# Rebalanced half-0 transposes, reordered prologue and batch schedule, and weight loads moved to the scalar queue in a five-engine cross-attention kernel

A Trainium2 kernel in raw Bass, reviewed for correctness before it was run.

## The reference

~~~python
import numpy as np
import jax
import jax.numpy as jnp
def _softmax(x, axis=-1):
    return jax.nn.softmax(x, axis=axis)
def _gelu(x):
    return jax.nn.gelu(x, approximate=True)
def _silu(x):
    return jax.nn.silu(x)
def _sigmoid(x):
    return jax.nn.sigmoid(x)
def _layernorm(x, axis=-1, eps=1e-05):
    m = jnp.mean(x, axis=axis, keepdims=True)
    v = jnp.var(x, axis=axis, keepdims=True)
    return (x - m) / jnp.sqrt(v + eps)
def _scatter_add(tgt, idx, src, axis=0):
    return tgt.at[idx].add(src)
def _segment_sum(src, seg, n):
    return jax.ops.segment_sum(src, seg, n)
kernel_name = 'mk_xattn_seq_d1_seqx_r2_d3dc25'
def setup_inputs(seed: int=0):
    np.random.seed(seed)
    _w = jnp.asarray
    def _rec_inputs():
        import jax
        import jax.numpy as jnp
        _rk = jax.random.key(seed)
        x = -0.0003929 + 0.9999 * jax.random.normal(jax.random.fold_in(_rk, 1), (8, 512, 1024), jnp.float32)
        _lenS = 512 - jax.random.randint(jax.random.fold_in(_rk, 7), (8,), 0, max(1, 512 // 4) + 1, jnp.int32)
        _lenS2 = 512 - jax.random.randint(jax.random.fold_in(_rk, 8), (8,), 0, max(1, 512 // 4) + 1, jnp.int32)
        _ctx_2048P = jax.random.normal(jax.random.fold_in(_rk, 11), (8, 16, 1024), jnp.float32)
        _ctx_2048c = jax.random.dirichlet(jax.random.fold_in(_rk, 511), 0.3 * jnp.ones((16,), jnp.float32), (8, 512))
        _ctx_2048t = jnp.einsum('bsk,bkd->bsd', _ctx_2048c, _ctx_2048P)
        _ctx_2048t = _ctx_2048t * jax.lax.rsqrt(jnp.mean(jnp.square(_ctx_2048t)) + 1e-12) * 0.953939
        ctx_2048 = 2.81802e-05 + 1.00001 * (_ctx_2048t + 0.3 * jax.random.normal(jax.random.fold_in(_rk, 611), (8, 512, 1024), jnp.float32))
        return (x, ctx_2048)
    x, ctx_2048 = _rec_inputs()
    def _L0_xattn_setup():
        import jax, jax.numpy as jnp
        import numpy as np
        B, C1, C2, N = (8, 512, 512, 1024)
        D = C2 // 8
        key = jax.random.key(seed)
        ks = jax.random.split(key, 8)
        s1 = 1.0 / np.sqrt(C1)
        s2 = 1.0 / np.sqrt(C2)
        return {'x1': jax.random.normal(ks[0], (B, C1, N), jnp.float32), 'x2': jax.random.normal(ks[1], (B, C2, N), jnp.float32), 'Wq': jax.random.uniform(ks[2], (D, C1), jnp.float32, -s1, s1), 'bq': jax.random.uniform(ks[3], (D,), jnp.float32, -s1, s1), 'Wk': jax.random.uniform(ks[4], (D, C2), jnp.float32, -s2, s2), 'bk': jax.random.uniform(ks[5], (D,), jnp.float32, -s2, s2), 'Wv': jax.random.uniform(ks[6], (C1, C2), jnp.float32, -s2, s2), 'bv': jax.random.uniform(ks[7], (C1,), jnp.float32, -s2, s2)}
    _L0_xattn_all = _L0_xattn_setup()
    _L0_xattn_in = {k: v for k, v in _L0_xattn_all.items() if k in ('Wq', 'bq', 'Wk', 'bk', 'Wv', 'bv')}
    del _L0_xattn_all
    return {'x': x, 'ctx_2048': ctx_2048, 'L0_xattn_Wq': _L0_xattn_in['Wq'], 'L0_xattn_bq': _L0_xattn_in['bq'], 'L0_xattn_Wk': _L0_xattn_in['Wk'], 'L0_xattn_bk': _L0_xattn_in['bk'], 'L0_xattn_Wv': _L0_xattn_in['Wv'], 'L0_xattn_bv': _L0_xattn_in['bv']}
def reference(x, ctx_2048, L0_xattn_Wq, L0_xattn_bq, L0_xattn_Wk, L0_xattn_bk, L0_xattn_Wv, L0_xattn_bv):
    import jax
    import jax.numpy as jnp
    def _L0_xattn_ref(x1, x2, Wq, bq, Wk, bk, Wv, bv):
        import jax, jax.numpy as jnp
        import numpy as np
        B, C1, C2, N = (8, 512, 512, 1024)
        D = C2 // 8
        q = jnp.einsum('bcn,dc->bnd', x1, Wq) + bq
        k = jnp.einsum('bcn,dc->bdn', x2, Wk) + bk[:, None]
        v = jnp.einsum('bcn,dc->bdn', x2, Wv) + bv[:, None]
        attn = jax.nn.softmax(jnp.einsum('bnd,bdm->bnm', q, k), axis=2)
        attn_out = jnp.einsum('bcm,bnm->bcn', v, attn)
        return attn_out + x1
    x = _L0_xattn_ref(x, ctx_2048, L0_xattn_Wq, L0_xattn_bq, L0_xattn_Wk, L0_xattn_bk, L0_xattn_Wv, L0_xattn_bv)
    return x
_drawn_inputs = setup_inputs
def setup_inputs(seed=0):
    import zlib
    import numpy as np
    out = dict(_drawn_inputs(seed))
    spreads = {}
    factors = {'L0_xattn_bq': 2.746, 'L0_xattn_bk': 8.0}
    for name, (base, spread) in spreads.items():
        noise = np.random.default_rng([zlib.crc32(name.encode()), seed]).standard_normal(out[name].shape)
        drawn = base * np.exp(spread * noise) if base else spread * noise
        out[name] = jnp.asarray(drawn.astype(out[name].dtype))
    for name, factor in factors.items():
        out[name] = (out[name] * factor).astype(out[name].dtype)
    return out
~~~

## The kernel before

This version passed the check below.

~~~python
from contextlib import ExitStack
import concourse.bass as bass
from concourse import mybir
F32 = mybir.dt.float32
F32R = mybir.dt.float32r
ACT = mybir.ActivationFunctionType
ALU = mybir.AluOpType
AX_X = mybir.AxisListType.X
B, C, N, D = 8, 512, 1024, 64
P = 128
KT = C // P
CT = C // P
MT = N // P
HALVES = 2
NH = N // HALVES
NT = NH // P
ST = HALVES * NT
OG = HALVES * CT
ACC = MT + OG
OUTS = 4
FREE = 2
def build(nc, x1_d, x2_d, wq_d, bq_d, wk_d, bk_d, wv_d, bv_d, out_d):
    with ExitStack() as ctx:
        def sb(name, shape, dt):
            return ctx.enter_context(nc.sbuf_tensor(name, shape, dt))
        def psum(name, shape):
            return ctx.enter_context(nc.psum_tensor(name, shape, F32))
        def sem(name):
            return ctx.enter_context(nc.semaphore(name))
        x1 = sb("x1", [P, 2 * KT * N], F32)
        x2 = sb("x2", [P, 2, N], F32)
        xs_hi = sb("xs_hi", [P, KT, N], F32R)
        xs_lo = sb("xs_lo", [P, KT, N], F32R)
        vt_hi = sb("vt_hi", [P, MT, C], F32R)
        vt_lo = sb("vt_lo", [P, MT, C], F32R)
        probs = sb("probs", [P, NT, N], F32)
        pt_hi = sb("pt_hi", [P, MT, NH], F32R)
        pt_lo = sb("pt_lo", [P, MT, NH], F32R)
        q_st = sb("q_st", [P, N], F32R)
        k_hh = sb("k_hh", [P, N], F32R)
        k_ll = sb("k_ll", [P, N], F32R)
        cross = sb("cross", [D, N], F32)
        full = sb("full", [D, N], F32)
        o_sb = sb("o_sb", [P, OUTS, NH], F32)
        wv_hi = sb("wv_hi", [P, KT, C], F32R)
        wv_lo = sb("wv_lo", [P, KT, C], F32R)
        wq_s = sb("wq_s", [P, KT, P], F32R)
        wk_s = sb("wk_s", [P, KT, P], F32R)
        ident = sb("ident", [P, P], F32)
        bias_q = sb("bias_q", [D, 1], F32)
        bias_k = sb("bias_k", [D, 1], F32)
        bias_v = sb("bias_v", [P, CT], F32)
        negmax = sb("negmax", [P, ST], F32)
        rowsum = sb("rowsum", [P, ST], F32)
        inv = sb("inv", [P, ST], F32)
        wv_raw = probs[:, 0:2, :].rearrange("p a (k c) -> p (a k) c", c=C)
        wq_raw = probs[:, 2, 0:KT * D].rearrange("p (k d) -> p k d", d=D)
        wk_raw = probs[:, 2, KT * D:2 * KT * D].rearrange("p (k d) -> p k d", d=D)
        x0_hi = pt_hi[:].rearrange("p (k a) n -> p k (a n)", k=KT)
        x0_lo = pt_lo[:].rearrange("p (k a) n -> p k (a n)", k=KT)
        acc_ps = psum("acc_ps", [P, 2, NH])
        s_ps = psum("s_ps", [P, 2, 2, NH])
        t_ps = psum("t_ps", [P, 2, NH])
        s_wk = sem("s_wk")
        s_wq = sem("s_wq")
        s_wv = [sem(f"s_wv_{k}") for k in range(KT)]
        s_x20 = [sem(f"s_x20_{k}") for k in range(KT)]
        s_x1 = [sem(f"s_x1_{k}") for k in range(KT)]
        s_x2 = [sem(f"s_x2_{i}") for i in range(2)]
        s_out = [sem(f"s_out_{i}") for i in range(OUTS)]
        s_id0 = sem("s_id0")
        s_id = sem("s_id")
        s_wkhi = sem("s_wkhi")
        s_wklo = sem("s_wklo")
        s_wqhi = sem("s_wqhi")
        s_wqlo = sem("s_wqlo")
        s_wvhi = sem("s_wvhi")
        s_wvlo = sem("s_wvlo")
        s_x1hi = sem("s_x1hi")
        s_x1lo_e = sem("s_x1lo_e")
        s_x1lo_o = sem("s_x1lo_o")
        s_x2hi = sem("s_x2hi")
        s_x2lo = sem("s_x2lo")
        s_q = sem("s_q")
        s_k = sem("s_k")
        s_qcross = sem("s_qcross")
        s_kcross = sem("s_kcross")
        s_qsum = sem("s_qsum")
        s_ksum = sem("s_ksum")
        s_qhi = sem("s_qhi")
        s_qlo = sem("s_qlo")
        s_khi = sem("s_khi")
        s_klo = sem("s_klo")
        s_s = sem("s_s")
        s_max = sem("s_max")
        s_exp = sem("s_exp")
        s_inv = sem("s_inv")
        s_norm = sem("s_norm")
        s_t = sem("s_t")
        s_thi = sem("s_thi")
        s_tlo = sem("s_tlo")
        s_v = sem("s_v")
        s_vhi = sem("s_vhi")
        s_o = sem("s_o")
        s_acc = sem("s_acc")
        block = ctx.enter_context(nc.Block())
        def x1_tile(b, k, lo=0, n=N):
            at = (b % 2) * (KT * N) + (k * N + lo)
            return x1[:, bass.ds(at, n)]
        def x2_raw0(k):
            return x1_tile(1, k)
        @block.sync
        def _(sp):
            def load_x2(b, k):
                sp.dma_start(x2[:, k % 2, :], x2_d[b, k * P:(k + 1) * P, :]).then_inc(s_x2[k % 2], 16)
            def store(b, h, c):
                g = h * CT + c
                sp.wait_ge(s_acc, b * ACC + FREE + MT + g + 1)
                sp.dma_start(out_d[b, c * P:(c + 1) * P, h * NH:(h + 1) * NH],
                             o_sb[:, g % OUTS, :]).then_inc(s_out[g % OUTS], 16)
            def batch(b, last):
                if not last:
                    nb = b + 1
                    sp.wait_ge(s_acc, b * ACC + FREE)
                    sp.wait_ge(s_x1hi, b * KT + KT)
                    sp.wait_ge(s_x2lo, b * KT + KT)
                    for k in range(KT):
                        sp.dma_start(x1_tile(nb, k),
                                     x1_d[nb, k * P:(k + 1) * P, :]).then_inc(s_x1[k], 16)
                    for k in range(2):
                        load_x2(nb, k)
                for h in range(HALVES):
                    for c in range(CT):
                        store(b, h, c)
                        if not last and h == 0 and c in (1, 2):
                            sp.wait_ge(s_x2lo, b * KT + KT + c)
                            load_x2(nb, 1 + c)
            sp.dma_start(wk_raw, wk_d.rearrange("(k p) d -> p k d", p=P)).then_inc(s_wk, 16)
            for k in range(KT):
                rows = slice(k * P, (k + 1) * P)
                sp.dma_start(x2_raw0(k), x2_d[0, rows, :]).then_inc(s_x20[k], 16)
                sp.dma_start(wv_raw[:, k, :], wv_d[rows, :]).then_inc(s_wv[k], 16)
                if k == 0:
                    sp.dma_start(bias_k[:], bk_d.rearrange("(d a) -> d a", a=1)).then_inc(s_wk, 16)
            for k in range(KT):
                sp.dma_start(x1_tile(0, k), x1_d[0, k * P:(k + 1) * P, :]).then_inc(s_x1[k], 16)
                if k == 0:
                    sp.dma_start(wq_raw, wq_d.rearrange("(k p) d -> p k d", p=P)).then_inc(s_wq, 16)
                    sp.dma_start(bias_q[:], bq_d.rearrange("(d a) -> d a", a=1)).then_inc(s_wq, 16)
                    sp.dma_start(bias_v[:], bv_d.rearrange("(p c) -> p c", p=P)).then_inc(s_wq, 16)
            with sp.Fori(0, B - 1) as b:
                batch(b, False)
            batch(B - 1, True)
            for i in range(OUTS):
                sp.wait_ge(s_out[i], 16 * (B * OG // OUTS + 1))
        @block.gpsimd
        def _(pool):
            def low(out, src, hi):
                return nc.gpsimd.tensor_tensor(out, src, hi.bitcast(F32), ALU.subtract)
            nc.gpsimd.memset(ident[:], 0.0).then_inc(s_id0, 1)
            pool.wait_ge(s_id0, 1)
            nc.gpsimd.affine_select(out=ident[:], in_=ident[:], compare_op=ALU.not_equal, fill=1.0, base=0,
                                    pattern=[[-1, P]], channel_multiplier=1).then_inc(s_id, 1)
            for k in (0, 2):
                pool.wait_ge(s_x1hi, k + 1)
                low(x0_lo[:, k, :], x1_tile(0, k), x0_hi[:, k, :]).then_inc(s_x1lo_e, 1)
            with pool.Fori(0, B - 1) as b:
                for k in (0, 2):
                    pool.wait_ge(s_x1hi, b * KT + KT + k + 1)
                    low(xs_lo[:, k, :], x1_tile(b + 1, k), xs_hi[:, k, :]).then_inc(s_x1lo_e, 1)
                for k in range(KT):
                    pool.wait_ge(s_x2hi, b * KT + KT + k + 1)
                    low(xs_lo[:, k, :], x2[:, k % 2, :], xs_hi[:, k, :]).then_inc(s_x2lo, 1)
        @block.scalar
        def _(act):
            def copy(out, in_):
                return nc.scalar.activation(out, in_, ACT.Copy)
            def round_x1(b, k):
                act.wait_ge(s_x1[k], (b + 1) * 16)
                copy(xs_hi[:, k, :], x1_tile(b, k)).then_inc(s_x1hi, 1)
            def round_x2(b, k):
                act.wait_ge(s_x2[k % 2], (b * 2 + k // 2 - 1) * 16)
                copy(xs_hi[:, k, :], x2[:, k % 2, :]).then_inc(s_x2hi, 1)
            def cross_rows(slot):
                return copy(cross[:], s_ps[D:2 * D, slot, :, :].rearrange("p a n -> p (a n)"))
            def q_post(b):
                act.wait_ge(s_q, b + 1)
                cross_rows(0).then_inc(s_qcross, 1)
                act.wait_ge(s_qsum, b + 1)
                copy(q_st[0:D, :], full[:]).then_inc(s_qhi, 1)
            def k_cross(b):
                act.wait_ge(s_k, b + 1)
                cross_rows(1).then_inc(s_kcross, 1)
            def k_high(b):
                act.wait_ge(s_ksum, b + 1)
                for half in range(2):
                    copy(k_hh[half * D:(half + 1) * D, :], full[:]).then_inc(s_khi, 1)
            def exp(b, t):
                act.wait_ge(s_max, b * ST + t + 1)
                nc.scalar.activation(probs[:, t % NT, :], s_ps[:, t % 2, :, :].rearrange("p a n -> p (a n)"),
                                     ACT.Exp, bias=negmax[:, t:t + 1],
                                     accum_out=rowsum[:, t:t + 1]).then_inc(s_exp, 1)
            def v_hi(b, m):
                act.wait_ge(s_v, b * MT + m + 1)
                copy(vt_hi[:, m, :], acc_ps[:, m % 2, :]).then_inc(s_vhi, 1)
            def t_hi(b, h, m):
                act.wait_ge(s_t, b * 2 * MT + h * MT + m + 1)
                copy(pt_hi[:, m, :], t_ps[:, m % 2, :]).then_inc(s_thi, 1)
            def batch(b, last):
                nb = b + 1
                if not last:
                    round_x1(nb, 0)
                    round_x1(nb, 1)
                t_hi(b, 0, MT - 2)
                t_hi(b, 0, MT - 1)
                exp(b, 4)
                if not last:
                    round_x1(nb, 2)
                exp(b, 5)
                if not last:
                    round_x1(nb, 3)
                exp(b, 6)
                exp(b, 7)
                if not last:
                    q_post(nb)
                    round_x2(nb, 0)
                    round_x2(nb, 1)
                for m in range(MT):
                    t_hi(b, 1, m)
                    if not last and m == 3:
                        round_x2(nb, 2)
                    if not last and m == 6:
                        round_x2(nb, 3)
                if last:
                    return
                k_cross(nb)
                k_high(nb)
                for t in range(NT):
                    exp(nb, t)
                for m in range(MT):
                    v_hi(nb, m)
                    if m >= 2:
                        t_hi(nb, 0, m - 2)
            act.wait_ge(s_wk, 2 * 16)
            copy(wk_s[:, :, 0:D], wk_raw).then_inc(s_wkhi, 1)
            for k in range(KT):
                act.wait_ge(s_x20[k], 16)
                copy(xs_hi[:, k, :], x2_raw0(k)).then_inc(s_x2hi, 1)
                act.wait_ge(s_wv[k], 16)
                copy(wv_hi[:, k, :], wv_raw[:, k, :]).then_inc(s_wvhi, 1)
            def round_x0(k):
                act.wait_ge(s_x1[k], 16)
                copy(x0_hi[:, k, :], x1_tile(0, k)).then_inc(s_x1hi, 1)
            act.wait_ge(s_wq, 3 * 16)
            copy(wq_s[:, :, 0:D], wq_raw).then_inc(s_wqhi, 1)
            round_x0(0)
            k_cross(0)
            v_hi(0, 0)
            round_x0(1)
            v_hi(0, 1)
            k_high(0)
            round_x0(2)
            v_hi(0, 2)
            round_x0(3)
            v_hi(0, 3)
            q_post(0)
            v_hi(0, 4)
            v_hi(0, 5)
            act.wait_ge(s_wqlo, 1)
            act.wait_ge(s_wklo, 1)
            act.wait_ge(s_wvlo, KT)
            exp(0, 0)
            exp(0, 1)
            v_hi(0, 6)
            exp(0, 2)
            v_hi(0, 7)
            exp(0, 3)
            for m in range(MT - 2):
                t_hi(0, 0, m)
            with act.Fori(0, B - 1) as b:
                batch(b, False)
            batch(B - 1, True)
        @block.vector
        def _(dve):
            def sub(out, a, hi):
                return nc.vector.tensor_tensor(out, a, hi.bitcast(F32), ALU.subtract)
            def join(bias, slot):
                return nc.vector.scalar_tensor_tensor(
                    out=full[:], in0=s_ps[0:D, slot, :, :].rearrange("p a n -> p (a n)"), scalar=bias[:, 0:1],
                    in1=cross[:], op0=ALU.add, op1=ALU.add)
            def q_sum(b):
                dve.wait_ge(s_qcross, b + 1)
                join(bias_q, 0).then_inc(s_qsum, 1)
            def q_low(b):
                dve.wait_ge(s_qhi, b + 1)
                sub(q_st[D:2 * D, :], full[:], q_st[0:D, :]).then_inc(s_qlo, 1)
            def k_sum(b):
                dve.wait_ge(s_kcross, b + 1)
                join(bias_k, 1).then_inc(s_ksum, 1)
            def k_low(b):
                for half in range(2):
                    dve.wait_ge(s_khi, b * 2 + half + 1)
                    sub(k_ll[half * D:(half + 1) * D, :], full[:], k_hh[0:D, :]).then_inc(s_klo, 1)
            def low_x1(b, k):
                dve.wait_ge(s_x1hi, b * KT + k + 1)
                sub(xs_lo[:, k, :], x1_tile(b, k), xs_hi[:, k, :]).then_inc(s_x1lo_o, 1)
            def neg_max(b, t):
                dve.wait_ge(s_s, b * ST + t + 1)
                nc.vector.tensor_reduce(negmax[:, t:t + 1], s_ps[:, t % 2, :, :].rearrange("p a n -> p (a n)"),
                                        AX_X, ALU.max, negate=True).then_inc(s_max, 1)
            def normalise(b, t):
                dve.wait_ge(s_exp, b * ST + t + 1)
                nc.vector.reciprocal(inv[:, t:t + 1], rowsum[:, t:t + 1]).then_inc(s_inv, 1)
                dve.wait_ge(s_inv, b * ST + t + 1)
                nc.vector.tensor_scalar(probs[:, t % NT, :], probs[:, t % NT, :], inv[:, t:t + 1], None,
                                        ALU.mult).then_inc(s_norm, 1)
            def v_lo(b, m):
                dve.wait_ge(s_vhi, b * MT + m + 1)
                sub(vt_lo[:, m, :], acc_ps[:, m % 2, :], vt_hi[:, m, :]).then_inc(s_acc, 1)
            def t_lo(b, h, m):
                dve.wait_ge(s_thi, b * 2 * MT + h * MT + m + 1)
                sub(pt_lo[:, m, :], t_ps[:, m % 2, :], pt_hi[:, m, :]).then_inc(s_tlo, 1)
            def out(b, h, c):
                g = h * CT + c
                dve.wait_ge(s_o, b * OG + g + 1)
                dve.wait_ge(s_out[g % OUTS], (b * HALVES + h + 1) * 16)
                nc.vector.scalar_tensor_tensor(
                    out=o_sb[:, g % OUTS, :], in0=acc_ps[:, g % 2, :], scalar=bias_v[:, c:c + 1],
                    in1=x1_tile(b, c, h * NH, NH), op0=ALU.add, op1=ALU.add).then_inc(s_acc, 1)
            def batch(b, last):
                nb = b + 1
                neg_max(b, 4)
                t_lo(b, 0, MT - 2)
                t_lo(b, 0, MT - 1)
                if not last:
                    low_x1(nb, 1)
                neg_max(b, 5)
                normalise(b, 4)
                out(b, 0, 0)
                neg_max(b, 6)
                normalise(b, 5)
                if not last:
                    low_x1(nb, 3)
                neg_max(b, 7)
                normalise(b, 6)
                out(b, 0, 1)
                normalise(b, 7)
                if not last:
                    q_sum(nb)
                    q_low(nb)
                out(b, 0, 2)
                for m in range(MT - 1):
                    t_lo(b, 1, m)
                out(b, 0, 3)
                t_lo(b, 1, MT - 1)
                out(b, 1, 0)
                if not last:
                    k_sum(nb)
                    k_low(nb)
                out(b, 1, 1)
                if last:
                    out(b, 1, 2)
                    out(b, 1, 3)
                    return
                neg_max(nb, 0)
                out(b, 1, 2)
                neg_max(nb, 1)
                normalise(nb, 0)
                neg_max(nb, 2)
                normalise(nb, 1)
                out(b, 1, 3)
                neg_max(nb, 3)
                normalise(nb, 2)
                normalise(nb, 3)
                for m in range(MT):
                    v_lo(nb, m)
                    if m >= 2:
                        t_lo(nb, 0, m - 2)
            for i in range(OUTS):
                nc.vector.memset(o_sb[:, i, 0:1], 0.0).then_inc(s_out[i], 16)
            nc.vector.memset(negmax[:], 0.0).then_inc(s_acc, FREE)
            nc.vector.memset(rowsum[:], 0.0).then_inc(s_tlo, FREE)
            dve.wait_ge(s_wkhi, 1)
            sub(wk_s[:, :, D:2 * D], wk_raw, wk_s[:, :, 0:D]).then_inc(s_wklo, 1)
            for k in range(KT):
                dve.wait_ge(s_x2hi, k + 1)
                sub(xs_lo[:, k, :], x2_raw0(k), xs_hi[:, k, :]).then_inc(s_x2lo, 1)
                dve.wait_ge(s_wvhi, k + 1)
                sub(wv_lo[:, k, :], wv_raw[:, k, :], wv_hi[:, k, :]).then_inc(s_wvlo, 1)
            def low_x0(k):
                dve.wait_ge(s_x1hi, k + 1)
                sub(x0_lo[:, k, :], x1_tile(0, k), x0_hi[:, k, :]).then_inc(s_x1lo_o, 1)
            dve.wait_ge(s_wqhi, 1)
            sub(wq_s[:, :, D:2 * D], wq_raw, wq_s[:, :, 0:D]).then_inc(s_wqlo, 1)
            k_sum(0)
            v_lo(0, 0)
            low_x0(1)
            v_lo(0, 1)
            k_low(0)
            v_lo(0, 2)
            low_x0(3)
            v_lo(0, 3)
            q_sum(0)
            q_low(0)
            v_lo(0, 4)
            v_lo(0, 5)
            neg_max(0, 0)
            neg_max(0, 1)
            normalise(0, 0)
            v_lo(0, 6)
            neg_max(0, 2)
            normalise(0, 1)
            v_lo(0, 7)
            neg_max(0, 3)
            normalise(0, 2)
            normalise(0, 3)
            for m in range(MT - 2):
                t_lo(0, 0, m)
            with dve.Fori(0, B - 1) as b:
                batch(b, False)
            batch(B - 1, True)
        @block.tensor
        def _(pe):
            def project_tile(weights, hi, lo, slot, k):
                for part, x in enumerate((hi, lo)):
                    for h in range(HALVES):
                        mm = nc.tensor.matmul(s_ps[:, slot, h, :], weights[:, k, :],
                                              x[:, k, h * NH:(h + 1) * NH],
                                              start=(k == 0 and part == 0), stop=(k == KT - 1 and part == 1))
                return mm
            def scores(t):
                for h in range(HALVES):
                    cols = slice(h * NH, (h + 1) * NH)
                    nc.tensor.matmul(s_ps[:, t % 2, h, :], q_st[:, t * P:(t + 1) * P], k_hh[:, cols],
                                     start=True, stop=False)
                    mm = nc.tensor.matmul(s_ps[:, t % 2, h, :], q_st[:, t * P:(t + 1) * P], k_ll[:, cols],
                                          start=False, stop=True)
                mm.then_inc(s_s, 1)
            def scores_next(b, t):
                if t == 0:
                    pe.wait_ge(s_qsum, b + 1)
                    pe.wait_ge(s_qlo, b + 1)
                    pe.wait_ge(s_klo, b * 2 + 2)
                elif t == 1:
                    pe.wait_ge(s_ksum, b + 1)
                else:
                    pe.wait_ge(s_exp, b * ST + t - 1)
                scores(t)
            def scores_here(b, t):
                pe.wait_ge(s_exp, b * ST + t - 1)
                scores(t)
            def turn(b, h, m):
                if m == 0:
                    pe.wait_ge(s_norm, b * ST + (h + 1) * NT)
                pe.wait_ge(s_tlo, b * 2 * MT + h * MT + m + 1)
                for i in range(NT):
                    mm = nc.tensor.transpose(t_ps[:, m % 2, i * P:(i + 1) * P],
                                             probs[:, i, m * P:(m + 1) * P], ident[:])
                mm.then_inc(s_t, 1)
            def v_tile(m, k):
                cols = slice(m * P, (m + 1) * P)
                for x, w in ((xs_hi, wv_hi), (xs_hi, wv_lo), (xs_lo, wv_hi)):
                    mm = nc.tensor.matmul(acc_ps[:, m % 2, :], x[:, k, cols], w[:, k, :],
                                          start=(k == 0 and w is wv_hi and x is xs_hi),
                                          stop=(k == KT - 1 and x is xs_lo))
                return mm
            def v_group(b, m):
                pe.wait_ge(s_acc, b * ACC + m + 1)
                for k in range(KT):
                    mm = v_tile(m, k)
                mm.then_inc(s_v, 1)
            def out_part(b, h, c, m):
                g = h * CT + c
                if m == 0:
                    pe.wait_ge(s_acc, b * ACC + MT + g + 1)
                if c == 0:
                    if h == 0 and m == MT - 1:
                        pe.wait_ge(s_acc, b * ACC + FREE + MT)
                    pe.wait_ge(s_tlo, b * 2 * MT + FREE + h * MT + m + 1)
                cols = slice(c * P, (c + 1) * P)
                for v, p in ((vt_hi, pt_hi), (vt_hi, pt_lo), (vt_lo, pt_hi)):
                    mm = nc.tensor.matmul(acc_ps[:, g % 2, :], v[:, m, cols], p[:, m, :],
                                          start=(m == 0 and v is vt_hi and p is pt_hi),
                                          stop=(m == MT - 1 and v is vt_lo))
                if m == MT - 1:
                    mm.then_inc(s_o, 1)
            def q_next(b):
                pe.wait_ge(s_exp, b * ST - 1)
                pe.wait_ge(s_x1lo_e, b * 2 + 2)
                pe.wait_ge(s_x1lo_o, b * 2 + 2)
                for k in range(KT):
                    mm = project_tile(wq_s, xs_hi, xs_lo, 0, k)
                mm.then_inc(s_q, 1)
            def k_next(b):
                pe.wait_ge(s_exp, b * ST)
                pe.wait_ge(s_x2lo, b * KT + KT)
                for k in range(KT):
                    mm = project_tile(wk_s, xs_hi, xs_lo, 1, k)
                mm.then_inc(s_k, 1)
            def batch(b, last):
                nb = b + 1
                for c in range(CT):
                    for m in range(MT):
                        if c < 2 and m % 4 == 0:
                            scores_here(b, NT + 2 * c + m // 4)
                        if c == 2 and m == 0 and not last:
                            q_next(nb)
                        out_part(b, 0, c, m)
                        if c == 0 and m in (1, 3):
                            turn(b, 0, MT - 2 + m // 2)
                        if c == CT - 1:
                            turn(b, 1, m)
                for c in range(CT):
                    for m in range(MT):
                        if not last:
                            if c == 1 and m == 0:
                                k_next(nb)
                            if (c, m) in ((2, 4), (3, 0), (3, 4)):
                                scores_next(nb, 2 * c + m // 4 - 5)
                        out_part(b, 1, c, m)
                if last:
                    return
                scores_next(nb, 3)
                for m in range(MT):
                    v_group(nb, m)
                    if m >= 2:
                        turn(nb, 0, m - 2)
            pe.wait_ge(s_id, 1)
            pe.wait_ge(s_wklo, 1)
            pe.wait_ge(s_acc, FREE)
            for k in range(KT):
                pe.wait_ge(s_x2lo, k + 1)
                mk = project_tile(wk_s, xs_hi, xs_lo, 1, k)
                if k == KT - 1:
                    mk.then_inc(s_k, 1)
                pe.wait_ge(s_wvlo, k + 1)
                for m in range(2):
                    mv = v_tile(m, k)
                    if k == KT - 1:
                        mv.then_inc(s_v, 1)
            v_group(0, 2)
            v_group(0, 3)
            pe.wait_ge(s_wqlo, 1)
            for k in range(KT):
                pe.wait_ge((s_x1lo_e, s_x1lo_o)[k % 2], k // 2 + 1)
                mq = project_tile(wq_s, x0_hi, x0_lo, 0, k)
            mq.then_inc(s_q, 1)
            v_group(0, 4)
            v_group(0, 5)
            scores_next(0, 0)
            scores_next(0, 1)
            v_group(0, 6)
            scores_next(0, 2)
            v_group(0, 7)
            scores_next(0, 3)
            for m in range(MT - 2):
                turn(0, 0, m)
            with pe.Fori(0, B - 1) as b:
                batch(b, False)
            batch(B - 1, True)
_INS = ["x", "ctx_2048", "L0_xattn_Wq", "L0_xattn_bq", "L0_xattn_Wk", "L0_xattn_bk", "L0_xattn_Wv", "L0_xattn_bv"]
def kernel(**inputs):
    import numpy as _np
    import concourse.bacc as _bacc
    from concourse import mybir as _mybir
    from concourse.bass_utils import run_bass_kernel_spmd as _run
    nc = _bacc.Bacc("TRN2", target_bir_lowering=False, num_devices=1)
    arrays, args = {}, []
    for name in _INS:
        a = _np.asarray(inputs[name])
        if a.ndim == 2:
            a = a.T
        if name == "L0_xattn_bv":
            a = a.reshape(CT, P).T.reshape(C)
        a = _np.ascontiguousarray(a)
        arrays[f"in_{name}_dram"] = a
        args.append(nc.dram_tensor(f"in_{name}_dram", a.shape, _mybir.dt.from_np(a.dtype), kind="ExternalInput").ap())
    out = nc.dram_tensor("out_dram", (B, C, N), F32, kind="ExternalOutput").ap()
    build(nc, *args, out)
    r = _run(nc, [arrays], core_ids=[0])
    return r.results[0]["out_dram"]
~~~

## The change

The change evens out the pipeline of a hand-synchronised cross-attention kernel. Half of the eight half-0 probability transposes (`VT = MT // 2`) now run beside the value projection, and the other four run between the first output matmuls of the batch. The prologue brings the query projection and the later score tiles forward past some value groups. The small weight and bias loads are issued from the scalar queue, so that the sync queue starts at once on the context and `Wv` rows.

~~~diff
--- before.py
+++ after.py
@@ -16,8 +16,9 @@
 NT = NH // P
 ST = HALVES * NT
 OG = HALVES * CT
 ACC = MT + OG
+VT = MT // 2
 OUTS = 4
 FREE = 2
 def build(nc, x1_d, x2_d, wq_d, bq_d, wk_d, bk_d, wv_d, bv_d, out_d):
     with ExitStack() as ctx:
@@ -134,21 +135,14 @@
                         store(b, h, c)
                         if not last and h == 0 and c in (1, 2):
                             sp.wait_ge(s_x2lo, b * KT + KT + c)
                             load_x2(nb, 1 + c)
-            sp.dma_start(wk_raw, wk_d.rearrange("(k p) d -> p k d", p=P)).then_inc(s_wk, 16)
             for k in range(KT):
                 rows = slice(k * P, (k + 1) * P)
                 sp.dma_start(x2_raw0(k), x2_d[0, rows, :]).then_inc(s_x20[k], 16)
                 sp.dma_start(wv_raw[:, k, :], wv_d[rows, :]).then_inc(s_wv[k], 16)
-                if k == 0:
-                    sp.dma_start(bias_k[:], bk_d.rearrange("(d a) -> d a", a=1)).then_inc(s_wk, 16)
             for k in range(KT):
                 sp.dma_start(x1_tile(0, k), x1_d[0, k * P:(k + 1) * P, :]).then_inc(s_x1[k], 16)
-                if k == 0:
-                    sp.dma_start(wq_raw, wq_d.rearrange("(k p) d -> p k d", p=P)).then_inc(s_wq, 16)
-                    sp.dma_start(bias_q[:], bq_d.rearrange("(d a) -> d a", a=1)).then_inc(s_wq, 16)
-                    sp.dma_start(bias_v[:], bv_d.rearrange("(p c) -> p c", p=P)).then_inc(s_wq, 16)
             with sp.Fori(0, B - 1) as b:
                 batch(b, False)
             batch(B - 1, True)
             for i in range(OUTS):
@@ -209,16 +203,16 @@
             def batch(b, last):
                 nb = b + 1
                 if not last:
                     round_x1(nb, 0)
+                for m in range(VT, MT):
+                    t_hi(b, 0, m)
+                exp(b, 4)
+                if not last:
                     round_x1(nb, 1)
-                t_hi(b, 0, MT - 2)
-                t_hi(b, 0, MT - 1)
-                exp(b, 4)
+                exp(b, 5)
                 if not last:
                     round_x1(nb, 2)
-                exp(b, 5)
-                if not last:
                     round_x1(nb, 3)
                 exp(b, 6)
                 exp(b, 7)
                 if not last:
@@ -238,10 +232,15 @@
                 for t in range(NT):
                     exp(nb, t)
                 for m in range(MT):
                     v_hi(nb, m)
-                    if m >= 2:
-                        t_hi(nb, 0, m - 2)
+                    if m >= MT - VT:
+                        t_hi(nb, 0, m - (MT - VT))
+            act.dma_start(wk_raw, wk_d.rearrange("(k p) d -> p k d", p=P)).then_inc(s_wk, 16)
+            act.dma_start(bias_k[:], bk_d.rearrange("(d a) -> d a", a=1)).then_inc(s_wk, 16)
+            act.dma_start(wq_raw, wq_d.rearrange("(k p) d -> p k d", p=P)).then_inc(s_wq, 16)
+            act.dma_start(bias_q[:], bq_d.rearrange("(d a) -> d a", a=1)).then_inc(s_wq, 16)
+            act.dma_start(bias_v[:], bv_d.rearrange("(p c) -> p c", p=P)).then_inc(s_wq, 16)
             act.wait_ge(s_wk, 2 * 16)
             copy(wk_s[:, :, 0:D], wk_raw).then_inc(s_wkhi, 1)
             for k in range(KT):
                 act.wait_ge(s_x20[k], 16)
@@ -257,26 +256,26 @@
             k_cross(0)
             v_hi(0, 0)
             round_x0(1)
             v_hi(0, 1)
+            round_x0(2)
             k_high(0)
-            round_x0(2)
+            round_x0(3)
             v_hi(0, 2)
-            round_x0(3)
+            q_post(0)
             v_hi(0, 3)
-            q_post(0)
             v_hi(0, 4)
-            v_hi(0, 5)
             act.wait_ge(s_wqlo, 1)
             act.wait_ge(s_wklo, 1)
             act.wait_ge(s_wvlo, KT)
             exp(0, 0)
             exp(0, 1)
+            v_hi(0, 5)
+            exp(0, 2)
+            exp(0, 3)
             v_hi(0, 6)
-            exp(0, 2)
             v_hi(0, 7)
-            exp(0, 3)
-            for m in range(MT - 2):
+            for m in range(VT):
                 t_hi(0, 0, m)
             with act.Fori(0, B - 1) as b:
                 batch(b, False)
             batch(B - 1, True)
@@ -329,15 +328,15 @@
                     in1=x1_tile(b, c, h * NH, NH), op0=ALU.add, op1=ALU.add).then_inc(s_acc, 1)
             def batch(b, last):
                 nb = b + 1
                 neg_max(b, 4)
-                t_lo(b, 0, MT - 2)
-                t_lo(b, 0, MT - 1)
-                if not last:
-                    low_x1(nb, 1)
+                for m in range(VT, MT):
+                    t_lo(b, 0, m)
                 neg_max(b, 5)
                 normalise(b, 4)
                 out(b, 0, 0)
+                if not last:
+                    low_x1(nb, 1)
                 neg_max(b, 6)
                 normalise(b, 5)
                 if not last:
                     low_x1(nb, 3)
@@ -373,10 +372,10 @@
                 normalise(nb, 2)
                 normalise(nb, 3)
                 for m in range(MT):
                     v_lo(nb, m)
-                    if m >= 2:
-                        t_lo(nb, 0, m - 2)
+                    if m >= MT - VT:
+                        t_lo(nb, 0, m - (MT - VT))
             for i in range(OUTS):
                 nc.vector.memset(o_sb[:, i, 0:1], 0.0).then_inc(s_out[i], 16)
             nc.vector.memset(negmax[:], 0.0).then_inc(s_acc, FREE)
             nc.vector.memset(rowsum[:], 0.0).then_inc(s_tlo, FREE)
@@ -396,26 +395,26 @@
             v_lo(0, 0)
             low_x0(1)
             v_lo(0, 1)
             k_low(0)
+            low_x0(3)
             v_lo(0, 2)
-            low_x0(3)
-            v_lo(0, 3)
             q_sum(0)
             q_low(0)
+            v_lo(0, 3)
             v_lo(0, 4)
-            v_lo(0, 5)
             neg_max(0, 0)
             neg_max(0, 1)
             normalise(0, 0)
-            v_lo(0, 6)
+            v_lo(0, 5)
+            normalise(0, 1)
             neg_max(0, 2)
-            normalise(0, 1)
-            v_lo(0, 7)
             neg_max(0, 3)
             normalise(0, 2)
+            v_lo(0, 6)
             normalise(0, 3)
-            for m in range(MT - 2):
+            v_lo(0, 7)
+            for m in range(VT):
                 t_lo(0, 0, m)
             with dve.Fori(0, B - 1) as b:
                 batch(b, False)
             batch(B - 1, True)
@@ -505,10 +504,10 @@
                             scores_here(b, NT + 2 * c + m // 4)
                         if c == 2 and m == 0 and not last:
                             q_next(nb)
                         out_part(b, 0, c, m)
-                        if c == 0 and m in (1, 3):
-                            turn(b, 0, MT - 2 + m // 2)
+                        if c == 0 and m < MT - VT:
+                            turn(b, 0, VT + m)
                         if c == CT - 1:
                             turn(b, 1, m)
                 for c in range(CT):
                     for m in range(MT):
@@ -522,10 +521,10 @@
                     return
                 scores_next(nb, 3)
                 for m in range(MT):
                     v_group(nb, m)
-                    if m >= 2:
-                        turn(nb, 0, m - 2)
+                    if m >= MT - VT:
+                        turn(nb, 0, m - (MT - VT))
             pe.wait_ge(s_id, 1)
             pe.wait_ge(s_wklo, 1)
             pe.wait_ge(s_acc, FREE)
             for k in range(KT):
@@ -538,23 +537,23 @@
                     mv = v_tile(m, k)
                     if k == KT - 1:
                         mv.then_inc(s_v, 1)
             v_group(0, 2)
-            v_group(0, 3)
             pe.wait_ge(s_wqlo, 1)
             for k in range(KT):
                 pe.wait_ge((s_x1lo_e, s_x1lo_o)[k % 2], k // 2 + 1)
                 mq = project_tile(wq_s, x0_hi, x0_lo, 0, k)
             mq.then_inc(s_q, 1)
+            v_group(0, 3)
             v_group(0, 4)
-            v_group(0, 5)
             scores_next(0, 0)
             scores_next(0, 1)
+            v_group(0, 5)
+            scores_next(0, 2)
+            scores_next(0, 3)
             v_group(0, 6)
-            scores_next(0, 2)
             v_group(0, 7)
-            scores_next(0, 3)
-            for m in range(MT - 2):
+            for m in range(VT):
                 turn(0, 0, m)
             with pe.Fori(0, B - 1) as b:
                 batch(b, False)
             batch(B - 1, True)
~~~

## The check

The check is the build for the chip, then a run in the instruction-level simulator with its race detector on. The run must end, and the outputs must be finite and agree with the reference within bounds. The ways it can end:

A. it passes
B. a data race: two accesses to the same memory (SBUF, PSUM or DRAM) that nothing orders, a PSUM bank conflict among them
C. a semaphore race: a wait that different increments can meet, or an increment or clear that is not ordered with a wait and can change what the wait sees
D. deadlock or hang: instructions wait on each other for ever, whether the build finds the cycle, the simulator stops, or the run times out
E. NaN or inf turns up in an output or on the way
F. wrong values: finite, but they differ from the reference by more than the check allows
G. a read of memory that was never written or still holds another tile's data, or an access out of bounds
H. the build refuses the kernel: no space, an operand or instruction that the hardware rules do not allow, or a check of the builder such as low-precision accumulation
I. the chip stops the program with an error

## The review, before the run

**`probs` reuse.** This is the riskiest point, because turns 4–7 of half 0 now run inside the batch while `exp(b, 4)` overwrites `probs[:, 0, :]`. ACT runs `for m in range(VT, MT): t_hi(b, 0, m)` before `exp(b, 4)`. `t_hi(b,0,7)` waits `s_t` ≥ 16b+8, so every half-0 transpose has finished reading. Safe. The later turns do not wait on `s_norm` themselves, but turn 0 already did on the same engine.

**`t_ps` banks.** `turn(b,0,m)` waits `s_tlo` ≥ 16b+m+1. With the seed of 2, that means `t_lo(b,0,m-2)` is done, which frees bank m%2. Order of turns, `t_hi` and `t_lo` is 0–3 in the prologue or tail, 4–7 in the batch, then half 1, the same on PE, ACT and DVE. The total is 16 per batch, so the counts hold on all trips.

**Batch head, deadlock.**
- PE runs scores 4, part 0, turn 4, part 1, turn 5, part 2, turn 6.
- Turn 6 needs 16b+7, which is `t_lo(b,0,4)`. DVE reaches it after `neg_max(b,4)`, whose scores are already issued. ACT reaches `t_hi(b,0,4)` after `round_x1(nb,0)`, which needs only a load gated on past work.
- Part m=4 needs `t_lo(b,0,4)`, and turn 4 is issued at m=0.
- `low_x1(nb,1)` now follows `out(b,0,0)`. That needs only column c=0 on PE, and `q_next` needs the lows only at c=2.
- `round_x1(nb,1)` follows `exp(b,4)`. Scores 6 and 7 need `exp(b,4)` and `exp(b,5)`, both reachable.

**Batch tail.** PE runs group 4, turn 0, group 5, turn 1, group 6, turn 2. ACT and DVE interleave identically. Turn 2 needs `t_lo(nb,0,0)`, which follows `v_lo(nb,4)`. No cycle.

**Prologue, `acc_ps`.** Group m waits `s_acc` ≥ m+1, so `v_lo(m-2)` is done. Group 3 needs `v_lo(1)` and group 4 needs `v_lo(2)`, which precedes `q_sum(0)` on DVE. `v_hi(0,2)` precedes `q_post(0)` on ACT, and group 2 precedes the query projection on PE. Group 5 needs `v_lo(3)`, group 6 `v_lo(4)`, group 7 `v_lo(5)`. All come earlier in DVE order than anything that depends on these groups.

**Prologue, `s_ps`.** Score 0 waits `s_qsum`, `s_qlo` and `s_klo`. Score 1 waits `s_ksum`. Scores 2 and 3 wait `s_exp` ≥ 1 and ≥ 2. `exp(0,0)` and `exp(0,1)` need only `neg_max` 0 and 1. `neg_max(0,2)` follows `normalise(0,1)` and `v_lo(0,5)`, and group 5 is issued before score 2. Closed.

**`cross` and `full`.** ACT's `k_high(0)` waits `s_ksum` before `q_post(0)` rewrites `cross`. DVE's `k_low(0)` waits both `s_khi` increments before `q_sum(0)` rewrites `full`.

**`x0_hi`/`x0_lo` over `pt_hi`/`pt_lo`.** The first `t_hi` follows `q_post(0)`, which waits `s_q`. The projection itself waited for all four lows.

**`xs_hi`/`xs_lo`.** `round_x1(nb,0)` still follows `v_hi(b,7)`, so every `v_group` read is complete. The DVE and Pool lows wait on `s_x1hi`, and the rounds stay in order 0–3.

**Scalar-queue loads.** `s_wk` gets 2×16 and is waited at 32; `s_wq` gets 3×16 and is waited at 48. Each wait takes the full count, which the Trainium skill's DMA page requires because partial values prove nothing. That page also lists plain ACT-issued DMAs as ordinary HWDGE. Bias readers on DVE are ordered through `s_kcross`, `s_qcross` and later increments. The raw areas are protected by the `s_wqlo`, `s_wklo` and `s_wvlo` waits before `exp(0,0)`.

**Output matmuls.** The `s_acc` waits at m=0 and at m=7 still cover `vt_hi`, `vt_lo` and the freed bank.

**Numerics and space.** Arithmetic and allocations are unchanged.

The place deserving least trust is the four-deep turn and part interleave at c=0, since PE there depends on DVE and ACT progress within the same batch. The counts close.

A 92%, B 2%, C 1%, D 3%, E 0.5%, F 0.5%, G 0.5%, H 0.4%, I 0.1%.

Forecast: A

## The result

The version passed the check.

## Which parts matter

Each of these was run through the same check:

- the change without its part at lines 143 to 243 (from `if k == 0:`) of the kernel before: deadlocked ("DeadlockException: Deadlock detected! / simulate(): machine quiescent with 31 timeline(s) still parked — deadlock: /   core 0 I-1060: parked on SemWait { wait: SyncWait { sync_type: semaphore, id: 123, ant_name: Some("s_wklo"), wait_mode: sem_ge_imm, wait_value: Some(1), wait_reg: None }, receive_overhead_ns: 12 }")
- the change without its part at lines 261 to 336 (from `k_high(0)`) of the kernel before: failed with a data race ("RaceCondition: Single-core race (core 0) / WRITE(pt_hi) without proper synchronization with prior op WRITE(pt_hi) which is Activation instruction #41, but this WRITE is only synchronized with Activation instructions through #40. / Prior Instruction I-360 : ACT Activation wait:S[s_t]>=5 out=[dt.float32r@pt_hi_set+2048:[[4096, 128], [1, 512]]] in=[dt.float32@t_ps_set:[[1024, 128], [1, 512]], 0, 1, 0] func=ActivationFunctionType.Copy  update:S[s_thi]++1")

## Why

**Loads.** The change takes five small DMAs off the sync queue and issues them on ACT ahead of ACT's first wait. `s_wk` gets 2×16 against `act.wait_ge(s_wk, 2 * 16)`, and `s_wq` gets 3×16 against 48.

The first left-out run tests this pairing. By the printed line range, that version still lacked the sync queue's `wk_raw` load (just above the range) and also lacked ACT's replacement (at the end of it). Only the restored `bias_k` load raises `s_wk`, so it stops at 16.

In code order, `act.wait_ge(s_wk, 2 * 16)` comes before ACT's `s_wkhi` increment. DVE has `dve.wait_ge(s_wkhi, 1)` before the `sub` that increments `s_wklo`. PE has `pe.wait_ge(s_wklo, 1)` before any projection. So PE waits on DVE, DVE on ACT, and ACT on a load that nobody issues. The tool's parked `s_wklo` wait agrees. Only PE can be standing there, because ACT's own `s_wklo` wait comes later in its code.

**Split of the half-0 indices.** `VT` = 4 divides the eight transposes: 0–3 in the prologue or tail, 4–7 in the batch head. PE (`turn(b, 0, VT + m)`), ACT (`for m in range(VT, MT)`) and DVE (the same loop with `t_lo`) all use the same cut. Each `pt_hi` slice is therefore written once per half, and `s_t`, `s_thi` and `s_tlo` rise by 16 per batch.

The second left-out run restored ACT's old prologue, which ends in `for m in range(MT - 2):`, and kept ACT's new batch. ACT's code then writes slices 4 and 5 twice in half 0. By its line range, the run also restored the old head of DVE's batch, from `t_lo(b, 0, MT - 2)` to `low_x1(nb, 1)`; the reported race does not rest on that.

The prior write has offset 2048 = 4×512 and waits `S[s_t]>=5`, which is `t_hi(0, 0, 4)`. Counting ACT's five DMAs and leaving out the waits, it is the 41st ACT instruction. Between the two writes ACT passes `t_hi(0, 0, 5)`, which waits for turn 5. Turn 5 needs `s_tlo` ≥ 6, so `t_lo(0, 0, 3)` and the 40th instruction, `t_hi(0, 0, 3)`, are done. That is the reported "through #40". The repeated wait on 5 is already met and orders nothing more.

**`probs` slot 0.** `exp(b, 4)` overwrites it. ACT first runs `t_hi(b, 0, 7)`, whose wait on 16b+8 means every half-0 transpose has read. An `exp(b, 4)` placed inside or before the loop would lose that order (not run).

**`t_ps` banks.** `pe.wait_ge(s_tlo, b * 2 * MT + h * MT + m + 1)`, with the seed of 2, requires `t_lo(m - 2)` before bank m%2 is rewritten. At c=0, turn 6 needs 16b+7, which is `t_lo(b, 0, 4)`. Behind it are `t_hi(b, 0, 4)` and turn 4, which PE issues two parts earlier. The chain runs backwards in code, so it closes.

**`low_x1(nb, 1)` after `out(b, 0, 0)`.** That output ends column c=0. `q_next`, which needs the low, comes at c=2. Moved behind `out(b, 0, 2)`, it would wait for matmuls that PE issues after `q_next`, and both would stop (not run).

**Prologue.** The query projection now precedes group 3 on PE, `q_post(0)` precedes `v_hi(0, 3)` on ACT, and `q_sum(0)` precedes `v_lo(0, 3)` on DVE. The three orders agree.

**Not settled.** Both partial runs mix old and new halves of one move, so neither isolates the c=0 interleave or the `low_x1` move. The full pass covers those only as a whole. No run shows whether anything became faster.

## On a chip

The pass says nothing about time. The Trainium skill's DMA page says that DMAs issued from different engines run on the same 16 DMA engines and save only issue time, so the gain from moving the small loads to ACT is open. Nothing shown compares the chip's float32r rounding with the simulator's.

## The review in hindsight

The forecast was right. The deciding step was "Order of turns, `t_hi` and `t_lo` is 0–3 in the prologue or tail, 4–7 in the batch, then half 1, the same on PE, ACT and DVE." The second left-out run breaks exactly this agreement and gets a race on `pt_hi` slice 4.

The step on the loads, "`s_wk` gets 2×16 and is waited at 32", is the count that fails in the first left-out run, where it reaches only 16.

The review also worked the c=0 chain with numbers (turn 6 needs `t_lo(b,0,4)`), rather than trusting that the reordering was symmetric.

It called the c=0 interleave the place deserving least trust. The partial runs do not test that interleave by itself, so they neither confirm nor refute the ranking. No real flaw shows.

## What to carry to other kernels

When a change moves the cut between prologue, loop head and loop tail, list the indices each engine handles on each side and check that all engines use the same cut. An index run twice on ACT, DVE or Pool can meet an already satisfied wait, and the race detector does not take program order on that engine as enough. When a load moves to another queue, recount its semaphore's increments against the full value waited for, since a removal without its replacement parks every engine downstream.
